# A change to a kernel

A Trainium2 kernel in raw Bass. Each change is traced through the code before it is run; then its result is given, and at the end why.

## The inputs

The reference program's inputs, by name, type and shape:

~~~text
x: float32 [3125, 256]
src: int32 [50000]
dst: int32 [50000]
edge_type_8: int32 [50000]
edge_weight: float32 [50000]
L0_gnn_weight: float32 [256, 256]
L0_gnn_bias: float32 [256]
L1_gnn_weight: float32 [8, 256, 256]
L1_gnn_bias: float32 [256]
~~~

## The kernel

This version passes the check below. Parts that the changes do not touch are left out, as marked.

~~~python
import concourse.bass as bass
from concourse import mybir
from contextlib import ExitStack
def gnn_kernel(nc, x, src, dst, etype, ew, w0, b0, w1, b1, out):
    f32, i32 = mybir.dt.float32, mybir.dt.int32
    bf16, f16, f32r = mybir.dt.bfloat16, mybir.dt.float16, mybir.dt.float32r
    ALU = mybir.AluOpType
    ACT = mybir.ActivationFunctionType
    ds = bass.ds
    P = 128
    N, D = x.shape
    E = src.shape[0]
    R = w1.shape[0]
    KC = D // P
    NB = -(-N // P)
    NFULL = N // P
    NREST = N - NFULL * P
    NP = NB * P
    EP = 125
    EC = E // EP
    CH = 2
    CCS = (200, 200, 110, 135, 155)
    NS = len(CCS)
    CC = max(CCS)
    G = 5
    OFF = [sum(CCS[0 if s < CH else CH:s]) for s in range(NS)]
    TGS = [-(-EP * c // P) for c in CCS]
    TS = [tg + NB - 1 for tg in TGS]
    T, TG = max(TS), max(TGS)
    MS = [sum(TS[:s]) for s in range(NS + 1)]
    GS = [sum(TGS[:s]) for s in range(NS + 1)]
    FR = 4
    SR = FR * G
    LAG = 4
    AH = 5
    OR = 10
    RF = 4
    RING = 4
    RR = 32
    ENDING = 20
    EARLY, SOON = 30, 45
    assert EP * EC == E and sum(CCS[:CH]) == EC == sum(CCS[CH:])
    assert all(c % G == 0 and EP * c % P and tg % RF == 0 and t % LAG == 0 and P < t <= 2 * P and RR < tg < 256
               for c, tg, t in zip(CCS, TGS, TS))
    BEHIND = (0, 8, 3, 3, 3)
    def at_step(m, c):
        if m == 1:
            return c * EARLY // SOON if c < SOON else EARLY + (c - SOON) * (TS[m] - ENDING - EARLY) // (CCS[m + 1] - SOON)
        return c * (TS[m] - ENDING) // CCS[m + 1]
    def columns_at(m, t):
        return [c for c in range(CCS[m + 1]) if at_step(m, c) == t]
    def every(m):
        return 4 if TS[m] > 190 else 2
    def chain(m):
        return every(m) * NB
    def place_step(m, j):
        first, last = chain(m) + 24, TS[m] - ENDING - 7
        return first + j * (last - first) // (PAIRS - 1)
    TU = 5
    SG = 8
    HR = 2
    TAIL = 28
    G1 = R // 2
    CP = 130
    CQ = CCS[0] - CP
    FIRST = [4 + 4 * b for b in range(NB)]
    FAST = 32
    def middle_on_vector(c):
        return c // G % 2 == 1
    assert CP % G == 0 and FIRST[-1] + 25 <= CP and NB == TU * TU and FAST % RF == 0 and FAST + NB <= P
    def last_apart(s):
        return s == NS - 1
    def begins(s, k):
        return EP * CCS[s] * k // (NB - 1 if last_apart(s) else NB)
    def ends(s, k):
        return TS[s] if k == NB - 1 else begins(s, k + 1) // P + k + 1
    ENDED = [ends(NS - 1, k) for k in range(NB)]
    READY = [ends(CH - 1, k) for k in range(NB)]
    NEED = [[t - min(k for k in range(NB) if t < ends(s, k)) for t in range(TS[s])] for s in range(NS)]
    assert all(0 <= b - a <= 1 for n in NEED for a, b in zip(n, n[1:])) and all(n[-1] == tg - 1 for n, tg in zip(NEED, TGS))
    RANK_UNIT = 32768
    Q = 32
    PARTS = ((0, RANK_UNIT), (Q, P), (2 * Q, 1))
    KP = 3 * Q
    OTHER = 2.0 ** 20
    PAIRS = (NB + 1) // 2
    XP = ((0, 6), (6, 12), (12, 18), (18, NFULL))
    HELD = 20
    NSF = (5, 5, 2, 2, 2)
    EPS = 1e-5
    KEY_LOW = 16
    table0 = nc.dram_tensor("table0", [NP, D], f32, kind="Internal").ap()
    table1 = nc.dram_tensor("table1", [R * NP, D], f32, kind="Internal").ap()
    tables = (table0, table1)
    scattered = nc.dram_tensor("scattered", [P * T, 2], f32, kind="Internal").ap()
    back_rows = scattered.rearrange("(p t) k -> p (t k)", p=P)
    def col0(s):
        return CP + sum(CCS[1:s]) if s else 0
    ctx = ExitStack()
    with ctx:
        def sb(name, shape, dt=f32):
            return ctx.enter_context(nc.sbuf_tensor(name, shape, dt))
        at = {}
        def sb_under(name, shape, dt=f32):
            at[name] = -(-nc.sbuf_base // 32) * 32
            return sb(name, shape, dt)
        def sb_over(under, name, shape, dt, off=0):
            return nc.alloc_sbuf_tensor_at(name, shape, dt, offset=at[under] + off)
        def sem(name):
            return ctx.enter_context(nc.semaphore(name))
# ... lines 111 to 143 left out
        lo16 = [sb(f"lo16_{k}", [EP, CC], f16) for k in range(2)]
        assert 2 * max(CCS[CH:]) <= EC and max(CCS[CH:]) <= CCS[0]
        hi32 = [sb_over(f"ew_part{2 * k}", f"hi32_{k}", [EP, CCS[0]], f32) for k in range(2)]
        lo32 = [sb_over(f"ew_part{1 + k}", f"lo32_{k}", [EP, EC - CCS[0]], f32, off=k * CCS[0] * 4) for k in range(2)]
# ... lines 148 to 192 left out
        before = sb_over("rows", "before", [P, P], f32, off=HELD * D * 4)
# ... lines 194 to 207 left out
        rows1 = sb_over("w1_hi", "rows1", [P, RR, D], f32)
        assert RR * D * 4 == 2 * KC * R * D * 4 and at["w1_sb"] == at["w1_hi"] + KC * R * D * 4
        done = rows0[:, 0:NB, :]
        oh_m = sb("oh_m", [P, OR, P])
# ... lines 212 to 221 left out
        bank = [ctx.enter_context(nc.psum_tensor(f"bank{i}", [P, 512], f32)) for i in range(8)]
        SB = (0, 1, 6)
        RANK = bank[7]
        def bank_h0(k):
            return bank[(5, 3)[k % 2]][:, 0:D].rearrange("p (k n) -> p k n", k=KC)
        def bank_t0(k):
            return bank[(4, 2)[k % 2]][:, 0:D]
        def ring_of(s):
            return (oh_p0, oh_f0) if s < CH else (oh_p, oh_f)
        def sorted_field(s, k):
            return bank[SB[k // 2]][:, k % 2 * TS[s]:(k % 2 + 1) * TS[s]]
        transposed = bank[1][:, 0:D].rearrange("p (k n) -> p k n", k=KC)
        def steps_of(s, h):
            return min(P, TS[s] - h * P)
        def index_steps(s, h):
            return bank[SB[0]][0:steps_of(s, h), h * P:(h + 1) * P]
        def index_tiles(s):
            return bank[SB[0]][:, 2 * P:2 * P + TGS[s]]
        def ring_rows(s):
            return rows1 if s >= CH else rows0
        def table_bank(q):
            return bank[5 + q % 2]
        def totals(s):
            return RANK[0:KP, 0:CCS[s]]
        def place_bank(s, j):
            return (bank[2] if s == 0 and j % 2 else RANK)[0:EP, :]
        def column(k):
            return RANK[0:KP, 320 + k:321 + k]
        def message_bank(m, t):
            pair = t // 2 + (MS[m] - MS[CH] if m >= CH else 0) // 2
            return bank[2 + pair % (3 if m == 1 else 4)][:, t % 2 * D:(t % 2 + 1) * D]
        def message_ring(m, t):
            if m in (1, CH) and t < RING:
                return RING
            return 6 if m == 1 else 2 * RING
# ... lines 257 to 329 left out
            def edges(a):
                return a.rearrange("(p c) -> p c", p=EP)
# ... lines 332 to 379 left out
        def _(pool):
# ... lines 381 to 403 left out
            def gathers(s, table):
# ... lines 405 to 408 left out
                for t in range(TGS[s]):
                    g = GS[s] + t
                    if s == 0 and t == FAST:
                        pool.wait_ge(s_index, 1)
                    if t % RF == 0:
                        before_t, m = t + RF - 1 - RR, s
                        if before_t < 0 and s not in (0, CH):
                            before_t, m = before_t + TGS[s - 1], s - 1
                        if before_t >= 0:
# ... lines 418 to 435 left out
            def mean(b):
                nc.scalar.activation(x1_sb[:, b, :], x_sb[:, b, :], ACT.Identity, scale=-1.0 / D,
                                     accum_out=st_mean[:, b:b + 1]).then_inc(s_stats[0], 1)
            def deviation(b):
                nc.scalar.activation(x1_sb[:, b, :], x_sb[:, b, :], ACT.Square, bias=st_mean[:, b:b + 1],
                                     accum_out=st_sq[:, b:b + 1]).then_inc(s_stats[0], 1)
# ... lines 442 to 493 left out
            def sort_group(s, c):
                scaled_fields(s, c // G, c // G % FR, c + (OFF[s] if s < CH else 0))
            def phase(m):
                for c in range(0, CCS[m + 1], G):
                    sort_group(m + 1, c)
# ... lines 499 to 545 left out
        def _(dve):
            steps = [0]
            def mark(ins):
                steps[0] += 1
                ins.then_inc(s_dve, 1)
            def settled():
                dve.wait_ge(s_dve, steps[0])
            def step(ins):
                mark(ins)
                settled()
            V = nc.vector
# ... lines 557 to 571 left out
            def chunk(a, s):
                return a[:, OFF[s]:OFF[s] + CCS[s]]
            def own(a, s):
                return a[:, 0:CCS[s]]
            def buckets(s):
                node = dst_i if s < CH else src_i
                step(V.tensor_scalar(own(tmp_i, s), chunk(node, s), 7, None, ALU.logical_shift_right))
                step(V.tensor_copy(own(bucket, s), own(tmp_i, s)))
            KEY_PIECES, POSITION_PIECES = 8, 7
# ... lines 581 to 607 left out
            def all_keys(s):
                for piece in range(KEY_PIECES):
                    keys(s, piece)
            def first_half(s):
                return pos_acc[:, 0:CCS[s]]
            def both_halves(s):
                return pos_acc[:, 0:2 * CCS[s]]
            def masks(s, b):
                V.tensor_scalar(mask[:, b * CCS[s]:(b + 1) * CCS[s]], own(bucket, s), iota_p[0:EP, b:b + 1], None,
                                ALU.is_equal).then_inc(s_mask, 1)
            def count_ahead(s, piece=None):
                if piece in (None, 0):
                    dve.wait_ge(s_total, s + 1)
                    step(V.tensor_copy(own(in_column, s), totals(s)))
                if piece in (None, 1):
                    step(V.tensor_tensor_scan(own(ahead, s), own(in_column, s), own(in_column, s), 0.0, ALU.add, ALU.max))
            def counts(s):
                return ahead[0:NB, CCS[s] - 1:CCS[s]]
# ... lines 626 to 639 left out
            def take_places(s, j):
                dve.wait_ge(s_places, j + (s * PAIRS + 1))
                dve.wait_ge(s_min, j + s * PAIRS)
                acc = first_half(s) if j == PAIRS - 1 else both_halves(s)
                V.tensor_tensor(acc, acc, place_bank(s, j)[:, 0:CCS[s] if j == PAIRS - 1 else 2 * CCS[s]],
                                ALU.min).then_inc(s_min, 1)
            def block_edges(s, piece=None):
                count_ahead(s, piece)
                if piece in (None, 2):
                    V.tensor_scalar(diag[:, :], ident_q[:, :], counts(s), None, ALU.mult).then_inc(s_diag, 1)
            def rank_chain(s, u):
                if 1 <= u <= 3:
                    block_edges(s, u - 1)
                if u == 5:
                    order_keys(s, 0)
                if u == 8:
                    order_keys(s, 1)
                if 12 <= u <= 17:
                    begin_blocks(s, u - 12)
                if u in (21, 22):
                    step_tiles(s, u - 21)
# ... lines 661 to 691 left out
                    V.scalar_tensor_tensor(col_end[0:NB, :], begin_end[:, 1:2], 1.0, col_rank[0:NB, :], ALU.add, ALU.add)
                    step(V.tensor_scalar(at_rank[:, :], iota_p[0:NB, 0:NB], col_rank[0:NB, 0:1], None, ALU.is_equal))
                    step(V.tensor_scalar(ended[:, 0:TS[s]], iota_t16[0:NB, 0:TS[s]], col_start[0:NB, 0:1], None, ALU.is_ge))
                    V.scalar_tensor_tensor(ended[:, 0:TS[s]], iota_t16[0:NB, 0:TS[s]], col_end[0:NB, 0:1], ended[:, 0:TS[s]],
                                           ALU.is_ge, ALU.subtract).then_inc(s_ended, 1)
            def step_tiles(s, piece=None):
                k, n_steps = s % 3, TS[s]
                if piece in (None, 0):
                    dve.wait_ge(s_tilerow, s + 1)
                    V.tensor_scalar(tile_off[k][:, 0:n_steps], RANK[0:1, 0:n_steps], -float(D), float((NB - 1) * D), ALU.mult, ALU.min)
                    V.tensor_tensor(step_tile[:, 0:n_steps], iota_t16[0:1, 0:n_steps], RANK[0:1, T:T + n_steps], ALU.add)
                    for h in range(2):
                        n = steps_of(s, h)
                        last = V.tensor_scalar(tile_col[0:n, h:h + 1], RANK[0:n, 2 * T + h:2 * T + h + 1], part[0:n, 0:1],
                                               float(h * P), ALU.add, ALU.add)
                    if s in (CH - 1, NS - 1):
                        row, off = (done_row, done_off) if s == NS - 1 else (ready_row, ready_off)
                        V.tensor_scalar(row[:, :], RANK[0:1, 448:448 + NB], float(P), None, ALU.mult)
                        V.tensor_scalar(off[:, :], RANK[0:1, 448:448 + NB], float(D), None, ALU.mult)
                    step(last)
                if piece in (None, 1):
                    step(V.tensor_scalar(slot_off[k][:, 0:n_steps], step_tile[:, 0:n_steps], float(GS[s]), None, ALU.add))
                    for h in range(2):
                        n = steps_of(s, h)
                        V.tensor_scalar(at_tile[s % 2][0:n, h, 0:TGS[s]], iota_t16[0:n, 0:TGS[s]], tile_col[0:n, h:h + 1], None,
                                        ALU.is_equal)
                    step(V.tensor_scalar(slot_off[k][:, 0:n_steps], slot_off[k][:, 0:n_steps], RR - 1, D.bit_length() - 1,
                                         ALU.bitwise_and, ALU.logical_shift_left))
                    V.sem_inc(s_tileoff, 1)
            def positions(s, piece):
                n = CCS[s]
                as_i = own(tmp_i, s)
                as_f, _, tile_f, rank_f = (own(a, s) for a in scratch)
                tile_i, rank_i = (own(scratch[k], s).bitcast(i32) for k in (0, 1))
                settled()
                if piece == 0:
                    dve.wait_ge(s_min, (s + 1) * PAIRS)
                    mark(V.tensor_tensor(as_f, pos_acc[:, 0:n], pos_acc[:, n:2 * n], ALU.min))
                elif piece == 1:
                    mark(V.tensor_scalar(as_i, as_f, OTHER, None, ALU.add))
                elif piece == 2:
                    V.tensor_scalar(tile_i, as_i, 7, 255, ALU.logical_shift_right, ALU.bitwise_and)
                    mark(V.tensor_scalar(rank_i, as_i, RANK_UNIT.bit_length() - 1, None, ALU.logical_shift_right))
                elif piece == 3:
                    V.tensor_copy(tile_f, tile_i)
                    mark(V.tensor_copy(rank_f, rank_i))
                elif piece == 4:
                    mark(V.tensor_scalar(as_i, as_i, P - 1, None, ALU.bitwise_and))
                elif piece == 5:
                    mark(V.tensor_tensor(own(pos_t[s % 2], s), tile_f, rank_f, ALU.add))
                else:
                    step(V.tensor_copy(own(pos_p[s % 2], s), as_i))
                    V.sem_inc(s_positions, 1)
            def all_positions(s):
                for piece in range(POSITION_PIECES):
                    positions(s, piece)
            group_of = [EP, P, G]
            def over_places(a, c):
                return a[:, c:c + G].rearrange("p (m g) -> p m g", m=1).broadcast_to(group_of)
            def sort_fields(s, c, group, r):
                places, into = ring_of(s)
                dve.wait_ge(s_sortfree, c + (G + col0(s)))
                V.tensor_tensor(places[:, r, :, :], iota_g16[0:EP, :, :], over_places(pos_p[s % 2], c),
                                ALU.is_equal).then_inc(s_ohp, 1)
                if s < CH:
                    dve.wait_ge(s_ohp, group + col0(s) // G + 1)
                    V.tensor_tensor(into[0][:, r, :, :], places[:, r, :, :], over_places(hi16[s % 2], c), ALU.mult)
                    V.tensor_tensor(into[1][:, r, :, :], places[:, r, :, :], over_places(lo16[s % 2], c), ALU.mult)
                if s == 0:
                    V.tensor_tensor(into[2][:, r, :, :], places[:, r, :, :], over_places(ew16[0], c), ALU.mult)
                    if middle_on_vector(c):
                        V.tensor_tensor(into[3][:, r, :, :], places[:, r, :, :], over_places(ew16[1], c), ALU.mult)
            def sort_tile(s, c):
                V.tensor_scalar(oh_t[:, c % SR, 0:TS[s]], iota_t16[0:EP, 0:TS[s]], pos_t[s % 2][:, c:c + 1], None,
                                ALU.is_equal).then_inc(s_sortready, 1)
            def steps_wide(a, s):
                return a[:, 0:TS[s]]
            def decode_index(s):
                q = s % 2
                dec_i, dec_j = (steps_wide(dec[k], s).bitcast(i32) for k in (0, 1))
                dec_f, dec_g = steps_wide(dec[2], s), steps_wide(dec[3], s)
                dve.wait_ge(s_sorted, s + 1)
                step(V.tensor_copy(dec_g, sorted_field(s, 0)))
                step(V.scalar_tensor_tensor(dec_f, dec_g, float(KEY_LOW * P), sorted_field(s, 1), ALU.mult, ALU.add))
                if s == 0:
                    dve.wait_ge(s_back, 16)
                    step(V.tensor_tensor(dec_f, dec_f, back[:, :, 0], ALU.add))
                step(V.tensor_copy(dec_i, dec_f))
                step(V.tensor_scalar(dec_j, dec_i, 7, None, ALU.logical_shift_right))
                V.tensor_scalar(steps_wide(idx[q], s).bitcast(f32), dec_j, -float(KEY_LOW), 0.0, ALU.add,
                                ALU.max).then_inc(s_idxstep, 1)
            def turn_index(s):
                dve.wait_ge(s_idxturned, s + 1)
                for h in range(2):
                    last = V.tensor_copy(idx_T[0:steps_of(s, h), h, :], index_steps(s, h))
                last.then_inc(s_idxT, 1)
            def fast_index():
                dve.wait_ge(s_fastturned, 1)
                V.tensor_copy(idx_T[:, 0, :], index_steps(0, 0)).then_inc(s_fastT, 1)
                dve.wait_ge(s_fasttile, 1)
                V.tensor_copy(idx[0][:, 0:FAST], index_tiles(0)[:, 0:FAST]).then_inc(s_fast, 1)
                dve.wait_ge(s_idxturned, 1)
                V.tensor_copy(idx_T[0:steps_of(0, 1), 1, :], index_steps(0, 1)).then_inc(s_idxT, 1)
            def tile_index(s):
                lo = 0 if s else FAST
                dve.wait_ge(s_idxtile, s + 1)
                V.tensor_copy(idx[s % 2][:, lo:TGS[s]], index_tiles(s)[:, lo:]).then_inc(s_index, 1)
            def decode_local(s):
                q = s % 2
                dec_i, dec_k = (steps_wide(dec[k], s).bitcast(i32) for k in (0, 3))
                dec_f, dec_g = steps_wide(dec[2], s), steps_wide(dec[3], s)
                at, weight = steps_wide(local[q], s), steps_wide(ew_s[q], s)
                step(V.tensor_scalar(dec_k, dec_i, P - 1, None, ALU.bitwise_and))
                step(V.tensor_copy(at, dec_k))
                step(V.tensor_scalar(dec_g, dec_f, 0.0, -2.0 * P, ALU.is_equal, ALU.mult))
                step(V.tensor_tensor(at, at, dec_g, ALU.add))
                if s < CH:
                    step(V.tensor_copy(dec_g, sorted_field(s, 2)))
                    step(V.tensor_tensor(dec_g, dec_g, sorted_field(s, 3), ALU.add))
                    step(V.tensor_tensor(weight, dec_g, sorted_field(s, 4), ALU.add))
                if s == 0:
                    step(V.tensor_tensor(weight, weight, back[:, :, 1], ALU.add))
                V.sem_inc(s_decoded, 1)
            def one_hot(s, t):
                slot = (MS[s] + t) % OR
                if s < CH:
                    V.tensor_scalar(oh_m[:, slot, :], iota_p[:, :], local[s % 2][:, t:t + 1],
                                    ew_s[s % 2][:, t:t + 1], ALU.is_equal, ALU.mult).then_inc(s_ohm, 1)
                else:
                    V.tensor_scalar(oh_m[:, slot, :], iota_p[:, :], local[s % 2][:, t:t + 1], None,
                                    ALU.is_equal).then_inc(s_ohm, 1)
            def offsets(s, t):
                _, got = nc.values_load_multi_w_load_instructions(
                    tile_off[s % 3][0:1, t:t + LAG], engines=[mybir.EngineType.DVE], min_val=0,
                    max_val=(NB - 1) * D, skip_runtime_bounds_check_because="step_tiles() clamps them")
                return got
            def accumulate(s, off, t):
                acc = (x1_sb if s < CH else agg1)[:, :, :].rearrange("p b d -> p (b d)")
                dve.wait_ge(s_acc, MS[s] + t + 1)
                V.tensor_tensor(acc[:, ds(off, D)], acc[:, ds(off, D)], message_bank(s, t), ALU.add).then_inc(s_acc, 1)
            def steps_of_phase(m, side=None, summed=None, after=None):
                for t in range(TS[m]):
                    back = (m, t - LAG) if t >= LAG else (m - 1, TS[m - 1] - LAG + t) if m not in (0, CH) else None
                    if back and t % LAG == 0:
                        got = offsets(*back)
                    if back and t % 2 == 0:
                        dve.wait_ge(s_msg, MS[back[0]] + back[1] + 2)
                    if m + 1 < NS:
                        for c in columns_at(m, t):
                            if c % G == 0:
                                sort_fields(m + 1, c, c // G, c // G % FR)
                            sort_tile(m + 1, c)
                    if side:
                        side(t)
                    if t + AH < TS[m]:
                        one_hot(m, t + AH)
                    elif m + 1 < NS:
                        one_hot(m + 1, t + AH - TS[m])
                    if back:
                        accumulate(back[0], got[t % LAG], back[1])
                        if summed and back[0] == m:
                            summed(back[1] + 1)
                    if after:
                        after(t)
            def last_sums(m, summed=None):
                got = offsets(m, TS[m] - LAG)
                for u in range(LAG):
                    t = TS[m] - LAG + u
                    if u % 2 == 0:
                        dve.wait_ge(s_msg, MS[m] + t + 2)
                    accumulate(m, got[u], t)
                    if summed:
                        summed(t + 1)
            def rank_side(m, t):
                s, gap = m + 2, every(m)
                if t % gap == 1 and t // gap < NB:
                    masks(s, t // gap)
                if chain(m) <= t < chain(m) + 23:
                    rank_chain(s, t - chain(m))
                if 0 <= t - chain(m) - 26 < KEY_PIECES:
                    keys(s, t - chain(m) - 26)
                for j in range(PAIRS):
                    if t == place_step(m, j) + (3 if gap == 4 else 2):
                        take_places(s, j)
                if 0 <= t - (TS[m] - ENDING - 3) < POSITION_PIECES:
                    positions(s, t - (TS[m] - ENDING - 3))
            def next_side(m, t):
                u = t - (TS[m] - ENDING)
                s = m + 1
                if u == BEHIND[s] + (3 if s < CH else 2):
                    decode_index(s)
                if u == (13 if s < CH else 9):
                    turn_index(s)
                if u == (14 if s < CH else 11):
                    decode_local(s)
                if u == (16 if s < CH else 13):
                    tile_index(s)
            def both_sides(m):
                def side(t):
                    if m + 2 < NS:
                        rank_side(m, t)
                    if m + 1 < NS:
                        next_side(m, t)
                return side
            def phase(m):
                if m + 2 < NS:
                    buckets(m + 2)
                steps_of_phase(m, side=both_sides(m))
            dve.wait_ge(s_dst, 16)
            buckets(0)
            for b in range(NB):
                masks(0, b)
            iota_q = iota_q16[0:NB, 0:3, :].rearrange("p a q -> p (a q)")
            step(V.tensor_scalar(ident_q[:, :], iota_q, part[0:NB, 0:1], None, ALU.is_equal))
            block_edges(0)
            order_keys(0)
            begin_blocks(0)
            dve.wait_ge(s_edges, 48)
            all_keys(0)
            for j in range(PAIRS):
                take_places(0, j)
            all_positions(0)
            scattered_cols = slice(CP, CCS[0])
            V.tensor_copy(pay[:, :, 1], ew_f[:, scattered_cols])
            V.scalar_tensor_tensor(pay[:, :, 0], hi16[0][:, scattered_cols], float(KEY_LOW * P),
                                   lo16[0][:, scattered_cols], ALU.mult, ALU.add)
            V.scalar_tensor_tensor(place[:, :], pos_p[0][:, scattered_cols], float(T), pos_t[0][:, scattered_cols],
                                   ALU.mult, ALU.add).then_inc(s_pay, 1)
            step(V.tensor_copy(ew16[0][:, :], ew_f[:, :]))
            V.tensor_copy(ew_part[0][:, :], ew16[0][:, :])
            step(V.tensor_tensor(ew_f[:, :], ew_f[:, :], ew16[0][:, :], ALU.subtract))
            step(V.tensor_copy(ew16[1][:, :], ew_f[:, :]))
            V.tensor_copy(ew_part[1][:, :], ew16[1][:, :])
            V.tensor_tensor(ew_part[2][:, :], ew_f[:, :], ew16[1][:, :], ALU.subtract).then_inc(s_ewpart, 1)
            dve.wait_ge(s_std[0], 1)
            step(V.reciprocal(rstd[:, :], st_std[:, :]))
            step(V.tensor_tensor(shift[:, :], st_mean[:, :], rstd[:, :], ALU.mult))
            V.sem_inc(s_norm[0], 1)
            def rank_part(c):
                if c == 1:
                    step_tiles(0)
                if c == 2:
                    buckets(1)
                if 3 <= c < 3 + NB:
                    masks(1, c - 3)
                if c == 32:
                    block_edges(1)
                if c == 42:
                    order_keys(1)
                if c == 52:
                    begin_blocks(1)
                if c == 62:
                    step_tiles(1)
                if c >= 74 and (c - 74) % 4 == 0 and (c - 74) // 4 < PAIRS:
                    take_places(1, (c - 74) // 4)
            dve.wait_ge(s_const, 3)
            for c in range(CP):
                if c % G == 0:
                    sort_fields(0, c, c // G, c // G % FR)
                sort_tile(0, c)
                rank_part(c)
            decode_index(0)
            fast_index()
            decode_local(0)
            tile_index(0)
            for u in range(AH):
                one_hot(0, u)
            all_keys(1)
            all_positions(1)
            dve.wait_ge(s_x1, 32)
            phase(0)
            x1_flat = x1_sb[:, :, :].rearrange("p b d -> p (b d)")
            def table_part(t):
                if t in (4, 8):
                    k = t // 4 - 1
                    dve.wait_ge(s_whi, k + 1)
                    V.tensor_tensor(w1_lo[:, k, :, :], w1_sb[:, k, :, :], w1_hi[:, k, :, :].bitcast(f32),
                                    ALU.subtract).then_inc(s_wlo, 1)
                for k in range(NB):
                    if t == READY[k] + LAG:
                        _, (off,) = nc.values_load_multi_w_load_instructions(
                            ready_off[0:1, k:k + 1], engines=[mybir.EngineType.DVE], min_val=0,
                            max_val=(NB - 1) * D,
                            skip_runtime_bounds_check_because="ready_off holds block numbers times D")
                        dve.wait_ge(s_acc, MS[1] + READY[k] + 1)
                        V.tensor_tensor(x1_flat[:, ds(off, D)], x1_flat[:, ds(off, D)], bias0[:, :],
                                        ALU.add).then_inc(s_biased, 1)
                        dve.wait_ge(s_biased, k + 1)
                        V.bn_stats(bn6[:, k, :], x1_flat[:, ds(off, D)]).then_inc(s_agg, 1)
                    if t == READY[k] + LAG + 1:
                        dve.wait_ge(s_agg, k + 1)
                        V.bn_aggr(mv[:, k, :], bn6[:, k, :]).then_inc(s_stats[1], 1)
                    if t == READY[k] + LAG + 6:
                        dve.wait_ge(s_std[1], k + 1)
                        V.reciprocal(rstd[:, k:k + 1], st_std[:, k:k + 1]).then_inc(s_recip, 1)
                    if t == READY[k] + LAG + 7:
                        dve.wait_ge(s_recip, k + 1)
                        V.scalar_tensor_tensor(shift[:, k:k + 1], mv[:, k, 0:1], -1.0, rstd[:, k:k + 1],
                                               ALU.mult, ALU.mult).then_inc(s_norm[1], 1)
                    if t == READY[k] + 19:
                        dve.wait_ge(s_hT[1], k + 1)
                        if k >= HR:
                            dve.wait_ge(s_mm[1], (k + 1 - HR) * G1)
                        V.tensor_tensor(hT_lo[:, k % HR, :, :], transposed, hT_hi[:, k % HR, :, :].bitcast(f32),
                                        ALU.subtract).then_inc(s_hlo, 1)
            dve.wait_ge(s_bias, 32)
            buckets(CH + 1)
            steps_of_phase(1, side=both_sides(1), after=table_part)
            last_sums(1)
            for t in range(TS[1], TS[1] + TAIL):
                table_part(t)
            for q in range(NB * G1 - SG, NB * G1):
                dve.wait_ge(s_stored1[q % SG], 16 * (q // SG + 1))
            V.tensor_copy(agg1[:, NB // 2:NB, :], bias1[:, :].rearrange("p (b d) -> p b d", b=1)
                          .broadcast_to([P, NB - NB // 2, D])).then_inc(s_agginit, 1)
            dve.wait_ge(s_agginit, 2)
            for m in range(CH, NS - 1):
                phase(m)
            agg_flat = agg1[:, :, :].rearrange("p b d -> p (b d)")
            def output(t):
                if t not in ENDED:
                    return
                k = ENDED.index(t)
                dve.wait_ge(s_acc, MS[NS - 1] + t + 1)
                if k < NB - 1:
                    _, (off,) = nc.values_load_multi_w_load_instructions(
                        done_off[0:1, k:k + 1], engines=[mybir.EngineType.DVE], min_val=0, max_val=(NB - 1) * D,
                        skip_runtime_bounds_check_because="done_off holds block numbers times D")
                    got, own = agg_flat[:, ds(off, D)], x1_flat[:, ds(off, D)]
                else:
                    got, own = agg1[:, k, :], x1_sb[:, k, :]
                V.scalar_tensor_tensor(done[:, k, :], got, 0.0, own, ALU.max, ALU.add).then_inc(s_final, 1)
            steps_of_phase(NS - 1, summed=output)
            last_sums(NS - 1, output)
        @block.tensor
        def _(pe):
            TE = nc.tensor
            pe.sem_inc(s_sortfree, SR)
            def count_block(s, b):
                if b == 0 and s:
                    pe.wait_ge(s_min, s * PAIRS)
                    pe.wait_ge(s_tileoff, s)
                pe.wait_ge(s_mask, s * NB + b + 1)
                last = TE.matmul(totals(s), tape[:, NB - 1 - b:NB - 1 - b + KP], mask[:, b * CCS[s]:(b + 1) * CCS[s]],
                                 start=(b == 0), stop=(b == NB - 1))
                if b == NB - 1:
                    last.then_inc(s_total, 1)
            def key_rows(s):
                pe.wait_ge(s_diag, s + 1)
                TE.matmul(RANK[0:NB, 208:208 + KP], ones[0:NB, 0:NB], diag[:, :], start=True,
                          stop=True).then_inc(s_keyrow, 1)
            def begin_blocks(s):
                pe.wait_ge(s_fewer, s + 1)
                kw = dict(start=True, stop=True)
                TE.matmul(column(0), lie_before[:, :], ones[0:NB, 0:1], **kw)
                TE.matmul(column(1), fewer[:, :], ones[0:NB, 0:1], **kw).then_inc(s_ordered, 1)
            def spread_places(s, j):
                bs = range(2 * j, min(2 * j + 2, NB))
                if j == 0:
                    pe.wait_ge(s_first, s + 1)
                    if s:
                        pe.wait_ge(s_tileoff, s + 1)
                    else:
                        pe.wait_ge(s_selw, 1)
                ahead_of = 2 if s == 0 else 1
                if j >= ahead_of:
                    pe.wait_ge(s_min, s * PAIRS + j + 1 - ahead_of)
                into, n_cols = place_bank(s, j), CCS[s]
                TE.matmul(into[:, 0:len(bs) * n_cols], rank_w[:, :], mask[:, bs[0] * n_cols:(bs[-1] + 1) * n_cols],
                          start=True, stop=False)
                for n, b in enumerate(bs):
                    last = TE.matmul(into[:, n * n_cols:(n + 1) * n_cols], sel_w[:, b, :], first16[:, 0:n_cols],
                                     start=False, stop=(n == len(bs) - 1))
                last.then_inc(s_places, 1)
            def step_tiles(s):
                pe.wait_ge(s_ended, s + 1)
                kw = dict(start=True, stop=True)
                TE.matmul(RANK[0:1, 0:TS[s]], part[0:NB, 0:1], ended[:, 0:TS[s]], **kw)
                TE.matmul(RANK[0:1, T:T + TS[s]], col_rank[0:NB, 0:1], ended[:, 0:TS[s]], **kw)
                for h in range(2):
                    n = steps_of(s, h)
                    TE.matmul(RANK[0:n, 2 * T + h:2 * T + h + 1], ended[:, h * P:h * P + n], col_rank[0:NB, 0:1], **kw)
                TE.matmul(RANK[0:1, 448:448 + NB], part[0:NB, 0:1], at_rank[:, :], **kw).then_inc(s_tilerow, 1)
            def turn_index(s):
                pe.wait_ge(s_idxstep, s + 1)
                steps = idx[s % 2][:, :].bitcast(f32)
                for h in range(2):
                    last = TE.transpose(index_steps(s, h), steps[:, h * P:h * P + steps_of(s, h)], ident[:, :])
                last.then_inc(s_idxturned, 1)
            def fast_index():
                pe.wait_ge(s_idxstep, 1)
                steps = idx[0][:, :].bitcast(f32)
                TE.transpose(index_steps(0, 0), steps[:, 0:P], ident[:, :]).then_inc(s_fastturned, 1)
                pe.wait_ge(s_fastT, 1)
                TE.matmul(index_tiles(0)[:, 0:FAST], idx_T[:, 0, :], at_tile[0][:, 0, 0:FAST], start=True,
                          stop=True).then_inc(s_fasttile, 1)
                pe.wait_ge(s_fast, 1)
                TE.transpose(index_steps(0, 1), steps[:, P:P + steps_of(0, 1)], ident[:, :]).then_inc(s_idxturned, 1)
            def tile_index(s):
                pe.wait_ge(s_idxT, s + 1)
                lo = 0 if s else FAST
                for h in range(2):
                    n = steps_of(s, h)
                    last = TE.matmul(index_tiles(s)[:, lo:], idx_T[0:n, h, :], at_tile[s % 2][0:n, h, lo:TGS[s]],
                                     start=(h == 0), stop=(h == 1))
                last.then_inc(s_idxtile, 1)
            def sort_edges(s, kind):
                for k in range(0, NSF[s], 2):
                    w = TS[s] * min(2, NSF[s] - k)
                    last = TE.matmul(bank[SB[k // 2]][:, 0:w], zeros16[0:EP, 0:P], zeros16[0:EP, 0:w],
                                     start=(kind == "open"), stop=(kind == "close"))
                if kind == "close":
                    last.then_inc(s_sorted, 1)
            def sort_column(s, c):
                pe.wait_ge(s_fieldready, c + (col0(s) + 1))
                pe.wait_ge(s_sortready, c + (col0(s) + 1))
                _, fields = ring_of(s)
                for k in range(NSF[s]):
                    last = TE.matmul(sorted_field(s, k), fields[k][:, c // G % FR, :, c % G], oh_t[:, c % SR, 0:TS[s]],
                                     start=False, stop=False)
                last.then_inc(s_sortfree, 1)
            rows_flat = [ring_rows(s)[:, :, :].rearrange("p r d -> p (r d)") for s in range(NS)]
            def slots(s, t):
                _, got = nc.values_load_multi_w_load_instructions(
                    slot_off[s % 3][0:1, t:t + LAG], engines=[mybir.EngineType.PE], min_val=0,
                    max_val=(RR - 1) * D, skip_runtime_bounds_check_because="step_tiles() masks them")
                return got
            def step_message(m, t, slot):
                pe.wait_ge(s_ohm, MS[m] + t + 1)
                if t == 0 or NEED[m][t] > NEED[m][t - 1]:
                    g = GS[m] + NEED[m][t]
                    pe.wait_ge(s_rows[g % RR], 16 * (g // RR + 1))
                if t % 2 == 0 and MS[m] + t >= message_ring(m, t):
                    pe.wait_ge(s_acc, MS[m] + t + 3 - message_ring(m, t))
                TE.matmul(message_bank(m, t), oh_m[:, (MS[m] + t) % OR, :], rows_flat[m][:, ds(slot, D)],
                          start=True, stop=True).then_inc(s_msg, 1)
            def phase(m, side=None):
                pe.wait_ge(s_decoded, m + 1)
                sort = m + 1 < NS
                if sort:
                    pe.wait_ge(s_index, m + 1)
                    sort_edges(m + 1, "open")
                for t in range(TS[m]):
                    if t % LAG == 0:
                        got = slots(m, t)
                    step_message(m, t, got[t % LAG])
                    if sort:
                        lag = BEHIND[m + 1]
                        for c in columns_at(m, t - lag):
                            sort_column(m + 1, c)
                        if t == TS[m] - ENDING + lag - 1:
                            sort_edges(m + 1, "close")
                        u = t - (TS[m] - ENDING)
                        if u == (11 if m + 1 < CH else 6):
                            turn_index(m + 1)
                        if u == (15 if m + 1 < CH else 10):
                            tile_index(m + 1)
                    if side:
                        side(t)
                    if m + 2 < NS:
                        ranks(m, t)
            def ranks(m, t):
                s, gap = m + 2, every(m)
                if t % gap == gap - 1 and t // gap < NB:
                    count_block(s, t // gap)
                if t == chain(m) + 4:
                    key_rows(s)
                if t == chain(m) + 9:
                    begin_blocks(s)
                if t == chain(m) + 18:
                    step_tiles(s)
                for j in range(PAIRS):
                    if t == place_step(m, j):
                        spread_places(s, j)
            pe.wait_ge(s_const, 1)
            for b in range(NB):
                count_block(0, b)
            key_rows(0)
            begin_blocks(0)
            for j in range(PAIRS):
                spread_places(0, j)
            pe.wait_ge(s_zero, 1)
            pe.wait_ge(s_w, 16)
            sort_edges(0, "open")
            pe.wait_ge(s_positions, 1)
            step_tiles(0)
            def table0_part(c):
                for b in range(NB):
                    if c == FIRST[b] + 4:
                        pe.wait_ge(s_h[0], b + 1)
                        if b > 1:
                            pe.wait_ge(s_hT[0], b - 1)
                        for j in range(KC):
                            last = TE.transpose(bank_h0(b)[:, j, :], h0[:, b % TU, j * P:(j + 1) * P], ident[:, :])
                        last.then_inc(s_tp[0], 1)
                    if c == FIRST[b] + 15:
                        pe.wait_ge(s_hT[0], b + 1)
                        if b > 1:
                            pe.wait_ge(s_staged, b - 1)
                        for j in range(KC):
                            last = TE.matmul(bank_t0(b), hT0[:, b % TU, j, :], w0_sb[:, j, :],
                                             start=(j == 0), stop=(j == KC - 1))
                        last.then_inc(s_mm[0], 1)
            for c in range(CP):
                sort_column(0, c)
                table0_part(c)
                if 4 <= c < 4 + NB:
                    count_block(1, c - 4)
                if c == 33:
                    key_rows(1)
                if c == 44:
                    begin_blocks(1)
                if c == 54:
                    step_tiles(1)
                if c >= 66 and (c - 66) % 4 == 0 and (c - 66) // 4 < PAIRS:
                    spread_places(1, (c - 66) // 4)
            sort_edges(0, "close")
            fast_index()
            tile_index(0)
            phase(0)
            def table_part(t):
                for k in range(NB):
                    if t == READY[k] + 13:
                        pe.wait_ge(s_h[1], k + 1)
                        if k:
                            pe.wait_ge(s_hlo, k)
                        for j in range(KC):
                            last = TE.transpose(transposed[:, j, :], h_ring[:, k % HR, j * P:(j + 1) * P], ident[:, :])
                        last.then_inc(s_tp[1], 1)
                    half = t - READY[k] - 18
                    if 0 <= half < G1 * KC:
                        g, j = divmod(half, KC)
                        q = k * G1 + g
                        if half == 0:
                            pe.wait_ge(s_hlo, k + 1)
                        if j == 0 and q >= 2:
                            pe.wait_ge(s_bankfree, q - 1)
                        for v, (h, w) in enumerate(((hT_hi, w1_hi), (hT_hi, w1_lo), (hT_lo, w1_hi))):
                            last = TE.matmul(table_bank(q)[:, :], h[:, k % HR, j, :],
                                             w[:, j, 2 * g:2 * g + 2, :].rearrange("p r d -> p (r d)"),
                                             start=(j + v == 0), stop=(j == KC - 1 and v == 2))
                        if j == KC - 1:
                            last.then_inc(s_mm[1], 1)
            pe.wait_ge(s_w, 16 * (1 + KC))
            phase(1, side=table_part)
            pe.wait_ge(s_wlo, KC)
            for t in range(TS[1], TS[1] + TAIL):
                table_part(t)
            for m in range(CH, NS):
                phase(m)
_INS = ['x', 'src', 'dst', 'edge_type_8', 'edge_weight', 'L0_gnn_weight', 'L0_gnn_bias', 'L1_gnn_weight', 'L1_gnn_bias']
_OUTS = [((3125, 256), 'float32')]
def kernel(**inputs):
    import numpy as _np
    import concourse.bacc as _bacc
    from concourse import mybir as _mybir
    from concourse.bass_utils import run_bass_kernel_spmd as _run
    nc = _bacc.Bacc("TRN2", target_bir_lowering=False, num_devices=1)
    arrays, args = {}, []
    for name in _INS:
        a = _np.ascontiguousarray(inputs[name])
        arrays[f"in_{name}_dram"] = a
        args.append(nc.dram_tensor(f"in_{name}_dram", a.shape, _mybir.dt.from_np(a.dtype), kind="ExternalInput").ap())
    for i, (shape, dtype) in enumerate(_OUTS):
        dt = _mybir.dt.from_np(_np.dtype(dtype))
        args.append(nc.dram_tensor(f"out_{i}_dram", shape, dt, kind="ExternalOutput").ap())
    gnn_kernel(nc, *args)
    r = _run(nc, [arrays], core_ids=[0])
    return r.results[0]["out_0_dram"]
~~~

## The check

Each version is built for the chip and then run in the instruction-level simulator with its race detector on. The run must end, and the outputs must be finite and agree with the reference within bounds. A version can fail by a data race, a semaphore race, a deadlock, NaN or inf, wrong values, a read of memory that it has not written, or a refusal by the build. The simulator fills memory that was never written with NaN and refuses most reads of bytes that still belong to an earlier tile.

## Change 1, to the kernel above

~~~diff
--- before.py
+++ after.py
@@ -864,8 +864,12 @@
                         summed(t + 1)
             def rank_side(m, t):
                 s, gap = m + 2, every(m)
-                if t % gap == 1 and t // gap < NB:
+                if m == 1 and t == LAG:
+                    buckets(s)
+                if t % gap == 1 and t // gap < NB and (m != 1 or t > gap):
                     masks(s, t // gap)
+                if m == 1 and t == gap:
+                    masks(s, 0)
                 if chain(m) <= t < chain(m) + 23:
                     rank_chain(s, t - chain(m))
                 if 0 <= t - chain(m) - 26 < KEY_PIECES:
@@ -882,10 +886,10 @@
                     decode_index(s)
                 if u == (13 if s < CH else 9):
                     turn_index(s)
-                if u == (14 if s < CH else 11):
+                if u == (15 if s < CH else 12):
+                    tile_index(s)
+                if u == (16 if s < CH else 14):
                     decode_local(s)
-                if u == (16 if s < CH else 13):
-                    tile_index(s)
             def both_sides(m):
                 def side(t):
                     if m + 2 < NS:
@@ -995,7 +999,6 @@
                         V.tensor_tensor(hT_lo[:, k % HR, :, :], transposed, hT_hi[:, k % HR, :, :].bitcast(f32),
                                         ALU.subtract).then_inc(s_hlo, 1)
             dve.wait_ge(s_bias, 32)
-            buckets(CH + 1)
             steps_of_phase(1, side=both_sides(1), after=table_part)
             last_sums(1)
             for t in range(TS[1], TS[1] + TAIL):
@@ -1144,7 +1147,7 @@
                         u = t - (TS[m] - ENDING)
                         if u == (11 if m + 1 < CH else 6):
                             turn_index(m + 1)
-                        if u == (15 if m + 1 < CH else 10):
+                        if u == (14 if m + 1 < CH else 9):
                             tile_index(m + 1)
                     if side:
                         side(t)
@@ -1152,7 +1155,9 @@
                         ranks(m, t)
             def ranks(m, t):
                 s, gap = m + 2, every(m)
-                if t % gap == gap - 1 and t // gap < NB:
+                if m == 1 and t == gap:
+                    count_block(s, 0)
+                if t % gap == gap - 1 and t // gap < NB and (m != 1 or t > gap):
                     count_block(s, t // gap)
                 if t == chain(m) + 4:
                     key_rows(s)
~~~

### Trace

1. Hunks in order, with no judgement.
 - DVE `rank_side`: for m=1, `buckets(3)` now runs at t=LAG=4 and `masks(3,0)` at t=4. This touches `tmp_i`, `bucket`, `mask`, `s_dve` and `s_mask`.
 - DVE `next_side`: `tile_index` moves from u=16/13 to 15/12, and `decode_local` from u=14/11 to 16/14 (s<CH / s>=CH). This touches `idx`, `local`, `ew_s`, `dec`, `s_index` and `s_decoded`.
 - `buckets(CH + 1)` before phase 1 is removed.
 - PE: `tile_index` moves from u=15/10 to 14/9. This touches bank 0 and `s_idxtile`.
 - PE `ranks`: for m=1, `count_block(3,0)` moves from t=3 to t=4. This touches RANK and `s_mask`.

2. Sizes. NB=25, EC=400, TGS=(196,196,108,132,152), TS=(220,220,132,156,176), MS=(0,220,440,572,728,904). `every(1)`=4 and `chain(1)`=100. With ENDING=20, u = t-(TS[m]-20), so the last trip of a phase is u=19.

3. Masks in phase 1. At t=4, `buckets(3)` runs first and both of its instructions go through `step`, so `bucket` is complete before `masks(3,0)`. Then t=5 gives b=1, t=49 gives b=12 and t=97 gives b=24. At t=1 the guard `t > gap` is false. All 25 masks occur once, in order, so `s_mask` passes 76 to 100 as before. Does a reader need `bucket` of s=3 between t=0 and t=4? The printed phase-1 trips 0..3 contain only `sort_fields(2,..)`, `sort_tile`, one-hots and accumulates. None names `bucket` or `tmp_i`, so this closes.

4. Does the delay overwrite something live? `tmp_i` was last used by `positions(2,·)` at phase 0, t=197..203, and piece 6 ends in `step`. `masks(2,·)` ended at t=97 of phase 0. `src_i` is read again for s=4 in phase 2, so it is not retired at t=4. No live value is lost in the printed lines.

5. PE `count_block(3,0)` at t=4, then b=1 at t=7 and b=24 at t=99. The wait is `s_mask` >= 76, met by DVE trip 4. Does DVE trip 4 wait on a later PE trip? It waits for `s_msg` >= MS[1]+2, which is messages 0 and 1, issued on PE trips 0 and 1. The DVE sort waits up to there are c=0 and c=5, the latter for `s_sortfree` >= 10+col0(2). All columns of s=1 plus the initial SR=20 give 20+col0(2). No cycle exists. The waits on `s_min` and `s_tileoff` remain in `count_block`, so RANK keeps its protection.

6. PE `tile_index` for m=0 at u=14 waits for `s_idxT` >= 2, which DVE `turn_index(1)` gives at u=13. That in turn needs `s_idxturned` from PE u=11. DVE `tile_index(1)` at u=15 waits for `s_idxtile` from PE u=14. PE message 214 waits for `s_acc` >= 214+3-8=209; the initial credit makes this the accumulate of 207, on DVE trip 211 (u=11). No cycle.

7. For m>=1, PE u=9 needs DVE `turn_index` at u=9, which needs PE u=6. The DVE message waits there trail by four trips. DVE `tile_index` at u=12 follows PE u=9. This also closes.

8. PSUM at the new order. PE `tile_index(1)` writes bank 0 columns 256..451. `decode_local(1)` reads `sorted_field(1,2)`, `(1,3)` and `(1,4)`, which are in banks 1, 1 and 6. For s>=CH `decode_local` reads no PSUM. The Trainium skill says that two engines on one bank and quadrant at once collide, but these are different banks. The `sort_edges(2,"open")` of the next phase waits for `s_decoded` first. No conflict here.

9. Next consumer of `decode_local`: `local` and `ew_s`. PE is guarded by `pe.wait_ge(s_decoded, m + 1)`. Who else reads them? DVE `one_hot(s,t)` reads `local[s % 2][:, t:t + 1]` and, for s<CH, `ew_s[s % 2][:, t:t + 1]`. It has no wait on `s_decoded`, so only program order behind `decode_local`, whose `step` calls wait for its writes, protects it.

10. When is the first one-hot of the next sort issued? `if t + AH < TS[m]` with AH=5 and TS[0]=220 holds up to t=214. At t=215, `elif m + 1 < NS` issues `one_hot(1, 0)`. There u = 215-200 = 15.

11. When is `decode_local(1)` issued? For s=1 < CH it is now at u=16, which is t=216. `side(t)` precedes the one-hot within a trip, but it is trip 216, one after trip 215. At t=215 side issues `tile_index(1)` only. Hence `one_hot(1,0)` comes before `decode_local(1)` in DVE program order. Before the change u=14 was t=214, ahead of it.

12. Does an earlier write fill the columns it reads? `decode_local(0)` writes `local[0]` and `ew_s[0]`. Slot 1 belongs to s=1 and s=3, and s=1 is first. The printed `decode_local` is the only writer of these names, so `local[1][:,0:1]` and `ew_s[1][:,0:1]` have no visible producer when trip 215 reads them. Their declarations are left out, so an overlay cannot be excluded; the verdict rests on the printed writer.

13. Consequence. The instruction computes `(iota_p == local) * ew`. With unwritten bytes the scalars are NaN, and the product with a NaN weight is NaN even where the compare gives 0. `oh_m[:, 220 % 10, :]` = slot 0 would feed message 0 of phase 1 and then the accumulator. The defective read itself comes before any of that. `one_hot(1,1)` at t=216 follows the decode and is correct.

14. The other phases: for s>=CH, `decode_local` is at u=14, before u=15, so those one-hots are covered. `decode_local` still finds `dec` from `decode_index` at u=11 or u=5. No printed instruction between overwrites `dec`.

15. Weighing. The moved buckets, masks, count and both `tile_index` moves close. The fault is `decode_local(1)` at t=216 after `one_hot(1,0)` at t=215 on the same in-order DVE queue, so it occurs on every schedule. It is forecast as a read of never-written `local[1]`/`ew_s[1]`. NaN on the way is the nearest alternative label.

Verdict before the run: it reads memory that it has not written, or goes out of bounds (chance of passing: 3 in 100).

### Result

The version read memory that it had not written, or went out of bounds.

~~~text
RuntimeError: Attempt to read data for sbuf tensor local1 (id: 102) accessed memory that's uninitialized
~~~

## Trying a fix

Steps 9 to 13 of the trace found this fault: the message's `local1` is likely `local[1]`, read by `one_hot(1, 0)` at trip 215 before `decode_local(1)` at u=16. The s<CH decode belongs at u=15, after the moved `tile_index`, whose order the change wanted.

~~~diff
--- before.py
+++ after.py
@@ -889,5 +889,5 @@
                 if u == (15 if s < CH else 12):
                     tile_index(s)
-                if u == (16 if s < CH else 14):
+                if u == (15 if s < CH else 14):
                     decode_local(s)
             def both_sides(m):
~~~

At trip 215 `side(t)` now runs `tile_index(1)`, then `decode_local(1)`, whose steps settle before `one_hot(1, 0)` in the same trip. The awaited tile matmul is on PE trip 214, which needs nothing from DVE trip 215, so no cycle appears. Later sorts keep u=14, one trip ahead of their first one-hot. What remains is a second fault in the moved masks or counts, or an overlay in left-out lines; both look unlikely. Chance of passing: 90 in 100.

The patched version passed the check.

The run confirms that decoding at u=15, ahead of the one-hot of the same trip, cures the fault; the patched version was not run on a chip. It gives up only one trip of the later decode; `tile_index` still comes first. For s>=CH the decode at u=14 already precedes the first one-hot at u=15, so nothing else needs mending there. The pass does not test the moved hunks one by one.

## Why change 1 failed

The rule comes from the code's order: `one_hot` has no wait for the decode, so each first one-hot of a sort must follow that sort's `decode_local`, whose `step` calls wait for its writes, in the vector queue. Before the change, decoding at u=14 supplied that order. The checker's refusal of never-written bytes only reports its loss.

A chip would meet this fault too (not run). The failing order would build the first one-hot of phase 1 from stale SBUF bytes, and `step_message` would use it as a matmul operand.

The trace in hindsight. Steps 10 and 11 decided it, and they hold. Some side points are described wrongly. Step 5 says "All columns of s=1 plus the initial SR=20 give 20+col0(2)"; `col0(2)` is 130 + 200 = 330, so the 130 columns of s=0 belong in the sum too. The total it writes, 20+col0(2) = 350, is right. Its finding of no cycle stands, since the wait is for 340. Step 7 lets the message waits trail by four trips; the wait for `back[1] + 2` on an even trip t also counts message t-3, so the newest one trails by three, and still no cycle follows. Step 9 asks who else reads `local` and `ew_s`, as if PE did; no PE line names them, and PE reads only the finished `oh_m` after its wait on `s_ohm`. Step 12 left open whether unseen declarations overlay older data; the message settles that the bytes read were uninitialized. The NaN of step 13 was not reached by the failing run.

To carry over. When a producer is moved later in a software-pipelined loop and its same-queue consumer has no wait, compute the consumer's first trip including its look-ahead, here `TS[m] - AH`, and the call order inside that trip.
